# A change to a kernel

A Trainium2 kernel in raw Bass. Each change is traced through the code before it is run; then its result is given, and at the end why.

## The kernel

This version passes the check below. Parts that the changes do not touch are left out, as marked.

~~~python
from contextlib import ExitStack
import concourse.bass as bass
import numpy as np
from concourse import mybir
F32 = mybir.dt.float32
F32R = mybir.dt.float32r
ACT = mybir.ActivationFunctionType
ALU = mybir.AluOpType
AX = mybir.AxisListType
P = 128
EPS = 1e-5
ROPE_BASE = 10000.0
MATS = "qkvo"
KC = 4
T = 2
LAG = 13
WARM_START, WARM_X = 14, 14
LOW = 5
EARLY = 8
BY_ACT = 2
NE = 3
def stage_order(B):
    N = 2 * B
    places = {}
    def put(place, *step):
        places.setdefault(place, []).append(step)
    def weight_rows(place, rows, gap, lead):
        for n, row in enumerate(rows):
            put(place + gap * n - lead, "w_load", *row)
            put(place + gap * n, "w_high", *row)
            put(place + gap * n + LOW, "w_low", *row)
    def layer_rows(layer, m):
        return [(layer, m, c) for c in range(KC)]
    def spread(first, count, units):
        last = {}
        for n, unit in enumerate(units):
            place = first + n * count // len(units)
            put(place, *unit)
            last[unit[:4]] = place
        return last
    def project(m, i, t):
        return [("project", m, i, t, c) for c in range(KC)]
    def turns(last):
        for step, place in last.items():
            put(place + 5, "rope_high", *step[1:])
            put(place + 7, "rope_low", *step[1:])
            put(place + 7, "spill", *step[1:])
    def shares(*stretches):
        last = {}
        for first, count, units in stretches:
            last.update(spread(first, count, units))
        return last
    for i in range(-1, N):
        p, ahead = 48 * i, i + 2
        if 0 <= i < 4:
            n, h = 1 + i // 2, i % 2
            for c in range(KC):
                put(p + 20 if i == 0 else p - 14, "mod_load", n, h, c)
            for place, kind in ((30, "mod"), (31, "mod_copy"), (34, "mod_turn"), (35, "mod_add")):
                put(p + place, kind, n, h)
        if ahead < N + 2:
            late = {N: 26, N + 1: 14}.get(ahead, 0)
            steps = {2: (1, 3, 4, 8, 11), B + 1: (-3, 0, 1, 5, 8)}.get(ahead, (-13, -5, -4, 1, 5))
            for place, step in zip(steps, (("stats", ahead, 0), ("stats", ahead, 1), ("norm", ahead), ("scale", ahead, 0), ("scale", ahead, 1))):
                put(p + late + place, *step)
            x_place = p + late + (31 if ahead == B else 16)
            for half in range(2):
                put(x_place + 3 * half, "turn_x", ahead, half)
                put(x_place + 2 + 3 * half, "x_high", ahead, half)
                put(x_place + 4 + 3 * half, "x_low", ahead, half)
        if ahead < N:
            if ahead >= B:
                put(p - 10, "ctx_load", ahead)
                put(p + 6, "ctx_split", ahead)
            k, q, v = (project(m, ahead, 0) + project(m, ahead, 1) for m in "kqv")
            if ahead < B:
                turns(spread(p + 29, 13, k))
                spread(p + 66, 11, v)
            elif ahead == N - 1:
                turns(shares((p + 29, 7, k[:4]), (p + 60, 12, k[4:])))
                turns(shares((p + 46, 12, q[:4]), (p + 74, 10, q[4:])))
                shares((p + 96, 12, v[:4]), (p + 110, 14, v[4:]))
            else:
                turns(spread(p + 18, 11, k))
                if ahead == B:
                    spread(p + 46, 7, v)
                else:
                    spread(p + 29, 13, v)
            if ahead < N - 1:
                turns(spread(p + 42, 13, q))
        if i >= 1:
            put(p + 32, "res_load", i - 1)
            spread(p + 55, 9, [("project", "o", i - 1, t, c) for cs in (range(KC - 1), (KC - 1,)) for t in range(T) for c in cs])
            put(p + 66, "store", i - 1)
        if i == N - 1:
            put(p + 68, "res_load", i)
            for c in range(KC - 1):
                spread(p + (73, 81, 98)[c], 6, [("project", "o", i, t, c) for t in range(T)])
        if i == N - 1:
            for j, begins in enumerate(((28, 31, 34), (49, 56, 86))):
                for c in range(NE):
                    put(p + begins[c], "early", c, j)
        if i == B - 2:
            weight_rows(p + 6, layer_rows(1, "k"), 3, 8)
            weight_rows(p + 19, layer_rows(1, "q"), 3, 8)
            weight_rows(p + 31, layer_rows(1, "v"), 3, 8)
        if i == B:
            weight_rows(p + 66, layer_rows(1, "o"), 3, 8)
        if i == N - 2:
            weight_rows(p + 45, [("ffn", k, 0) for k in (0, 2, 4, 1, 3, 5, 6, 7)], 5, 15)
    for G in range(2 * N):
        for n, kind in ((24, "log"), (25, "max_split"), (30, "max_turn"), (31, "max_copy"), (32, "max_rows")):
            put(24 * G + n, kind, G)
    for quad in range(2, 4 * N):
        put(12 * quad - 20, "stack", "k", quad)
        put(12 * quad - 17, "stack", "q", quad)
    for G in range(2 * N):
        place = 3 * (8 * G + LAG + 8) + 2
        for n, kind in enumerate(("mix", "o_split", "o_low")):
            put(place + n, kind, G)
    rows = {m: layer_rows(0, m) for m in MATS}
    for c, row in enumerate(rows["o"]):
        put(4 * c + 4, "w_high", *row)
        put(4 * c + 4 + LOW, "w_low", *row)
    yield ("warm", WARM_START)
    yield ("ones",)
    for h in range(2):
        yield ("mod_load", 0, h, None)
        if h == 0:
            yield ("x_load", 0)
    for row in rows["k"]:
        yield ("w_load", *row)
    for row in rows["q"]:
        yield ("first_load", *row)
    for t in range(T):
        yield ("stats", 0, t)
    yield ("norm", 0)
    for t in range(T):
        yield ("scale", 0, t)
    def split(m, cs, after=None):
        for c in cs:
            yield ("w_high", *rows[m][c])
            yield ("w_low", *rows[m][c])
            if after:
                yield ("w_load", *rows[after][c])
    def rotated(m, t):
        for kind in ("rope_high", "rope_low", "spill"):
            yield (kind, m, 0, t)
    for h in range(2):
        yield ("mod", 0, h)
        yield ("mod_copy", 0, h)
        yield ("mod_turn", 0, h)
        yield ("mod_add", 0, h)
    yield from split("k", (0, 1))
    for half in range(2):
        yield ("turn_x", 0, half)
    for half in range(2):
        yield ("x_high", 0, half)
        yield ("x_low", 0, half)
    yield from split("k", (2, 3))
    yield ("warm", WARM_X)
    for row in rows["v"]:
        yield ("w_load", *row)
    yield from split("q", range(KC))
    early = [step for place in sorted(places) if place < -24 for step in places.pop(place)]
    turns_of_x = ("turn_x", "x_high", "x_low")
    yield from project("k", 0, 0)
    yield from (step for step in early if step[0] in ("stats", "norm"))
    yield from project("q", 0, 0)
    yield from (step for step in early if step[0] == "scale")
    yield from rotated("k", 0)
    yield from project("k", 0, 1)
    yield from rotated("q", 0)
    for quad in range(2):
        yield ("stack", "k", quad)
    yield from (step for step in early if step[0] in turns_of_x)
    yield from project("q", 0, 1)
    yield from rotated("k", 1)
    for quad in range(2):
        yield ("stack", "q", quad)
    yield from split("v", range(KC), "o")
    yield from rotated("q", 1)
    yield ("b1_load",)
    for place in sorted(place for place in places if place < 0):
        yield from places.pop(place)
    for t in range(T):
        yield from project("v", 0, t)
    HEADS = 16 * N
    for n in range(HEADS + LAG + 6):
        for part in range(3):
            if part == 0 and n < HEADS:
                yield ("scores", n)
            if part == 1 and n >= LAG and n - LAG < HEADS:
                yield ("weigh", n - LAG)
            if part == 2 and n < HEADS:
                yield ("total", n)
            for step in places.pop(3 * n + part, ()):
                yield step
    assert not places, places
    for t in range(T):
        yield ("project", "o", N - 1, t, KC - 1)
    yield ("store", N - 1)
def block_kernel(nc, x, condT, ctxT, lnT, lnb, attnT, w1T, b1, w2T, b2, cos, sin, pick, ident_in, x1, x2, out):
    B, L, D = x.shape
    H = 2 * pick.shape[1]
    HD = D // H
    HALF = HD // 2
    F = b1.shape[1] * P
    HG = H // 2
    FC = F // P
    ROWS = 3 * HD
    OH = 4
    MROWS = ROWS + 2
    N_ITEMS = 2 * B
    order = list(stage_order(B))
    kinds = {}
    nth = {}
    for step in order:
        kinds[step[0]] = kinds.get(step[0], 0) + 1
        nth[step] = kinds[step[0]]
    products, raw_turn = {}, {}
    for step in order:
        if step[0] == "project" and step[4] == KC - 1:
            products[step[1:4]] = len(products) + 1
    ropes = {}
    for m, i, t in products:
        if m in "qk":
            ropes[m, i, t] = len(ropes) + 1
    values, sums = {}, {}
    for m, i, t in products:
        if m == "v":
            values[i, t] = len(values) + 1
        if m == "o":
            sums[i, t] = len(sums) + 1
    NW = 4
    slot_loads, turn = [0] * NW, 0
    for step in order:
        if step[0] == "w_load":
            slot = turn % NW
            turn += 1
        elif step[0] == "mod_load" and step[1]:
            slot = step[3]
        else:
            continue
        slot_loads[slot] += 1
        raw_turn[step] = (slot, slot_loads[slot])
    raw_before, held = {}, {}
    for step in order:
        if step in raw_turn:
            slot = raw_turn[step][0]
            raw_before[step] = held.get(slot)
            held[slot] = step
    bank_users = []
    for step in order:
        if step[0] == "turn_x":
            bank_users.append(step)
        elif (step[0] == "project" and step[4] == 0) or step[0] in ("mod", "mod_turn", "early"):
            bank_users.append(step)
    bank_turn = {step: n for n, step in enumerate(bank_users)}
    NB = 3
    score_users = [step for step in order if step[0] in ("scores", "weigh", "max_turn", "mix")]
    score_turn = {step: n for n, step in enumerate(score_users)}
    NS = 5
    with ExitStack() as whole:
        turned = {m: nc.dram_tensor(f"{m}_turned", (2, D, 2, L), F32, kind="Internal").ap() for m in "qk"}
        def sem(name):
            return whole.enter_context(nc.semaphore(name))
        def keep(name, shape, dt=F32):
            return whole.enter_context(nc.sbuf_tensor(name, shape, dt))
        ident = keep("ident", [P, P])
        gb = keep("gb", [P, 3, 2 * KC, B])
        neg_half = keep("neg_half", [P, 4])
        w_hi, w_lo = (keep(f"w_{part}", [P, 4 * KC, D], F32R) for part in ("hi", "lo"))
        xx_hi, xx_lo = (keep(f"xx_{part}", [P, 2, KC, L], F32R) for part in ("hi", "lo"))
        res = keep("res", [P, T, D])
        b1_sb = keep("b1_sb", [P, F // P])
        x_out, b1_in = sem("x_out"), sem("b1_in")
        v_kept = [keep(f"v_kept{n}", [P, T, D]) for n in range(2)]
        def early_hidden(c):
            return v_kept[c // 2][:, c % 2, :]
        def hidden_row(k):
            c = k // 2
            if k % 2 == 0:
                return w1T[:, c * P:(c + 1) * P].rearrange("(k p) f -> p k f", p=P)
            return w2T[c * P:(c + 1) * P, :]
        def hidden_view(k, raw):
            return raw.rearrange("p (k f) -> p k f", k=KC) if k % 2 == 0 else raw
        w_split = sem("w_split")
        with ExitStack() as stage:
            def sb(name, shape, dt=F32):
                return stage.enter_context(nc.sbuf_tensor(name, shape, dt))
            w_raw = sb("w_raw", [P, NW, D])
            ln_b = sb("ln_b", [P, 3, 2 * KC])
            cond_sb = sb("cond_sb", [P, (KC + 1) * B])
            cos_sb = sb("cos_sb", [P, L])
            sin_sb = sb("sin_sb", [P, L])
            xn = sb("xn", [P, T, D])
            stats = sb("stats", [P, T, 6])
            mv = sb("mv", [P, T, 2])
            rstd_in = sb("rstd_in", [P, T])
            rstd = sb("rstd", [P, T])
            xT = sb("xT", [P, KC, L])
            (x_hi, ctx_hi), (x_lo, ctx_lo) = ([both[:, n, :, :] for n in range(2)] for both in (xx_hi, xx_lo))
            rope_c = [sb(f"rope_c{n}", [P, 2, L]) for n in range(2)]
            rope_s = sb("rope_s", [P, 2, L])
            NT = 2
            rot_hi, rot_lo = (sb(f"rot_{part}", [P, NT, 2, L], F32R) for part in ("hi", "lo"))
            NQ = 6
            qT = sb("qT", [MROWS, NQ, OH, L], F32R)
            kT = sb("kT", [MROWS, NQ, OH, L], F32R)
            NV = 3
# ... lines 312 to 318 left out
            NP = 9
# ... lines 320 to 322 left out
            def psum(name, n):
                return stage.enter_context(nc.psum_tensor(name, [P, n, 512], F32))
# ... lines 325 to 338 left out
            STACKS = {"q": 2, "k": 3}
# ... lines 340 to 356 left out
            def by_halves(w, row, m):
                if m not in ("q", "k"):
                    return w[:, row, :]
                return w[:, row, :].rearrange("p (s h d) -> p h s d", s=2, d=HALF)
            def bank(step):
                return bank_turn[step] % NB
# ... lines 363 to 381 left out
            def score_bank(step):
                return score_turn[step] % NS
            def scores_left(step):
                n = score_turn[step] - NS
                if n < 0:
                    return None
                old = score_users[n]
                return {"scores": total_done, "weigh": exp_done, "max_turn": maxes_copied, "mix": o_lo_done}[old[0]], nth[old]
            def sides(m, i):
                if m == "o":
                    return o_hi, o_lo
                if i < B and i % 2 == 0 or B <= i < N_ITEMS and m in "kv" or i == N_ITEMS + 1:
                    return ctx_hi, ctx_lo
                return x_hi, x_lo
            def x_users(i):
                before = i - 2 if i < B or i > N_ITEMS else i - 1
                readers = "qkv" if before < B else "q" if i <= N_ITEMS else "kv"
                return max(products[m, before, t] for m in readers for t in range(T))
            def raw_row(layer, m, c):
                if (layer, m) == (0, "q"):
                    return first_q[c], first_q_in[c], 16
                slot, loads = raw_turn["w_load", layer, m, c]
                return w_raw[:, slot, :], raw_in[slot], 16 * loads
            def raw_left(step):
                old = raw_before[step]
                if old is None:
                    return None
                if old[0] == "w_load":
                    return w_split, nth["w_low", *old[1:]]
                return mod_turned, nth["mod_turn", *old[1:3]]
            def x_ready(m, i, c):
                if m == "o":
                    return o_lo_done, 2 * i + c // 2 + 1
                half = c // 2
                if m in "kv" and i >= B:
                    return ctx_low_done, 2 * (i - B) + half + 1
                return x_low_done, nth["x_low", i, half]
            def last_use(m, layer, c):
                return nth["project", m, layer * B + B - 1, 1, c]
            def rot_free(n):
                m, i, t = list(ropes)[n - 1 - NT]
                return spilled[m][t], 32 * (i + 1)
            def attention_tensor(eng):
                for step in order:
# ... lines 426 to 506 left out
                    elif kind == "max_turn":
                        G = step[1]
# ... lines 509 to 513 left out
                    elif kind == "weigh":
                        n = step[1]
                        quad, j = divmod(n, OH)
                        if n % HG == 0:
                            G = n // HG
# ... lines 519 to 525 left out
                    elif kind == "mix":
                        G = step[1]
# ... lines 528 to 541 left out
            def attention_scalar(eng):
# ... lines 543 to 545 left out
                for step in order:
# ... lines 547 to 585 left out
                    elif kind == "x_high":
# ... lines 587 to 591 left out
                        eng.activation(sides("q", i)[0][:, ks, :], xT[:, ks, :], ACT.Copy).then_inc(x_hi_done, 1)
                    elif kind == "ctx_split":
                        i = step[1]
                        eng.wait_ge(ctx_in, 16 * (i - B + 1))
# ... lines 596 to 606 left out
                    elif kind == "max_copy":
                        G = step[1]
# ... lines 609 to 613 left out
                    elif kind == "max_rows":
                        G = step[1]
# ... lines 616 to 634 left out
                    elif kind == "log":
                        G = step[1]
# ... lines 637 to 647 left out
                    elif kind == "o_split":
                        G = step[1]
# ... lines 650 to 656 left out
            def attention_vector(eng):
# ... lines 658 to 660 left out
                for step in order:
# ... lines 662 to 749 left out
                    elif kind == "max_split":
                        G = step[1]
# ... lines 752 to 762 left out
                    elif kind == "o_low":
                        G = step[1]
# ... lines 765 to 783 left out
            def attention_gpsimd(eng):
                eng.wait_ge(constants_set, 1)
                for step in order:
# ... lines 787 to 793 left out
                    elif kind == "x_low":
# ... lines 795 to 798 left out
                        eng.tensor_tensor(lo[:, ks, :], xT[:, ks, :], hi[:, ks, :].bitcast(F32), ALU.subtract).then_inc(x_low_done, 1)
                    elif kind == "ctx_split":
                        i = step[1]
                        for half in range(2):
# ... lines 803 to 820 left out
                def load_x(i):
                    layer, b = divmod(i, B)
                    if i:
                        eng.wait_ge(x_turned, nth["turn_x", i - 1, 1])
                    if layer:
                        eng.wait_ge(x_out, 16 * (i - B + 1))
                    eng.dma_start(xn[:, :, :], (x, x1, x2)[layer][b].rearrange("(t p) d -> p t d", p=P)).then_inc(x_in, 16)
# ... lines 828 to 911 left out
        with ExitStack() as stage:
            def sb(name, shape, dt=F32):
                return stage.enter_context(nc.sbuf_tensor(name, shape, dt))
            U = 4 * P
            UT = U // P
            NU = B * L // U
            PER = U // L
            PAIRS = FC // 2
            W_PLACE = {1: 0, 2: 1, 4: 2, 5: 3, 6: 4, 7: 5, 3: 6}
            X_PLACE = {n: n - 1 for n in range(1, 8)}
            PRODUCTS = ((1, 2, 5, 6), (7,), (4, 3))
            BANK = {5: 1, 3: 1, 2: 2}
            OPENS = (1, 5, 2)
            X_ORDER = (1, 2, 3, 7, 5, 6, 4)
            NX = len(X_ORDER)
            WF = 2 * P
            cw_hi, cw_lo = ([sb(f"cw_{part}{n}", [P, 7 * WF], F32R) for n in range(2)] for part in ("hi", "lo"))
            s_sb = sb("s_sb", [P, 4, WF])
            NR = 4
# ... lines 931 to 941 left out
            def factors(part, kept):
                return [[kept[:, n // 2, 2 * (n % 2):2 * (n % 2) + 2, :] if s == 0 and n < 4 else sb(f"xf_{part}{s}{n}", [P, 2, L], F32R)
                         for n in range(7)] for s in range(2)]
            xf_hi, xf_lo = factors("hi", xx_hi), factors("lo", xx_lo)
            NH = 3
# ... lines 947 to 950 left out
            ps_y = stage.enter_context(nc.psum_tensor("ps_y", [P, UT, 512], F32))
            ps_h = stage.enter_context(nc.psum_tensor("ps_h", [P, 4, 512], F32))
# ... lines 953 to 962 left out
            def down_row(c):
                return 2 * c + 1 if 2 * c + 1 < EARLY else c + EARLY // 2 if c + EARLY // 2 < 4 * KC else 2 * (c + EARLY // 2 - 4 * KC)
            def up_place(c):
                n = c - EARLY // 2
                return divmod(n, 3) if n < 6 else (1, n - 6) if n < 9 else (0, n - 9)
            def up_row(c):
                if 2 * c < EARLY:
                    return w_hi[:, 2 * c, :], w_lo[:, 2 * c, :]
                buffer, n = up_place(c)
                cols = slice(n * D, (n + 1) * D)
                return cw_hi[buffer][:, cols], cw_lo[buffer][:, cols]
            def row_of(k):
                if k % 2 == 0:
                    return up_row(k // 2)
                return w_hi[:, down_row(k // 2), :], w_lo[:, down_row(k // 2), :]
            def factor_buffer(p):
                return (p + 1) % 2
            def pair_raw(p, n):
                return 2 * FC - EARLY + 2 * p + n
            def hidden_order():
                ahead = EARLY
                def next_x(u, first):
                    if u == NU:
                        return []
                    halves = [(j, half) for j in range(PER) for half in range(2)]
                    steps = [(place, ("norm", u, j)) for j, place in enumerate((2, 6))]
                    steps += [(place, ("scale", u, j)) for j, place in enumerate((3, 7))]
                    steps += [(place, ("turn", u, *jh)) for jh, place in zip(halves, (4, 5, 8, 9))]
                    steps += [(place, ("factor_low", u, n)) for n, place in enumerate((8, 9, 11, 12, 13, 14, 15))]
                    steps += [(place, ("factor", u, n)) for n, place in enumerate((6, 7, 10, 11, 12, 13, 14))]
                    if first == 0:
                        steps = [(place + (place < 10) - (step[0].startswith("factor") and step[2] == NX - 1), step) for place, step in steps]
                    return steps
# ... lines 996 to 998 left out
                for c in range(NE, FC):
                    if c == FC - 2:
                        yield ("weights", 0)
                    yield ("up", c)
                    while ahead < min(EARLY + 2 * (c - NE) + 4, 2 * FC):
                        yield ("split", ahead)
                        ahead += 1
                    for done in range(NE) if c == NE else (c - 1,) if c < FC - 1 else ():
                        yield ("down", 0, done)
# ... lines 1008 to 1033 left out
            def bank(p, n):
                return BANK[n] if n in BANK else 3 * (p % 2)
            def ups(p, n):
                return FC - NE + 7 * p + n
            def chunk_up(c):
                return c - NE + 1
            def gelus(a):
                if a < FC:
                    return a + 1
                p, n = divmod(a - FC, 2)
                return FC + 3 * p + 2 + n
            def downs(a):
                u, c = divmod(a, FC)
                if c == FC - 1:
                    return y_done, UT * (u + 1)
                return down_done, a + 1 - u
            def turned(u, j, half):
                return 2 * (PER * (u - 1) + j) + half + 1
            def hidden_tensor(eng):
                ahead = pairs_begun = 0
                for step in hidden:
                    if step[0] == "turn":
                        u, j, half = step[1:]
                        n = turned(u, j, half)
                        ahead = n
                        if n > 1:
                            eng.wait_ge(fx_full, n - 1)
# ... lines 1061 to 1081 left out
                    elif step[0] == "products":
# ... lines 1083 to 1091 left out
                        for n in PRODUCTS[part]:
                            if n == 2 and p:
                                eng.wait_ge(c_done, 3 * p - 2)
                            if n == 2 and ahead:
                                eng.wait_ge(fx_full, ahead)
                            if n == 5:
                                eng.wait_ge(*((c_done, 3 * p) if p else (gelu_done, FC)))
# ... lines 1099 to 1129 left out
            def weights_free(p):
                return ups(p - 2, 7) if p >= 2 else chunk_up(FC - 1) if p else chunk_up(FC - 4)
            def split_free(k):
                if k % 2 == 0:
                    c = k // 2
                    return max((chunk_up(old) for old in range(EARLY // 2, c) if up_place(old) == up_place(c)), default=0)
                row = down_row(k // 2)
                return chunk_up(row // 2) if NE <= row // 2 < EARLY // 2 else 0
            def hidden_scalar(eng):
                def round_hidden(a):
                    if a >= NH:
                        eng.wait_ge(*downs(a - NH))
                    eng.activation(h_hi[a % NH][:, :], h_sb[a % 2][:, :], ACT.Copy).then_inc(h_hi_done, 1)
                def copy_sum(p, n):
                    eng.wait_ge(up_done, ups(p, (1, 4, 5)[n]))
                    eng.activation(u_sb[n][:, :], ps_h[:, bank(p, 1), 0:L], ACT.Copy).then_inc(u_copied, 1)
                def second_chunk(p):
                    a = FC + 2 * p + 1
                    c = a % FC
                    eng.wait_ge(c_done, 3 * p + 3)
                    eng.activation(h_sb[1][:, :], h_sb[1][:, :], ACT.Gelu, bias=b1_sb[:, c:c + 1]).then_inc(gelu_done, 1)
                    eng.wait_ge(gelu_done, gelus(a))
                    round_hidden(a)
# ... lines 1153 to 1224 left out
            def factor_of(n):
                return (xb[0][0], xb[0][1], xb[1][1], t_sb, xb[1][0], t_sb, xb[0][1])[n]
            def factor_ready(u, n):
                if n < 3:
                    return fx_full, turned(u, *((0, 0), (0, 1), (1, 1))[n])
                return t_done, 4 * (u - 1) + n - 2
            def hidden_vector(eng):
                eng.memset(half_sb[:, :], -0.5).then_inc(half_set, 1)
                def rest_of_hidden(a):
                    eng.wait_ge(h_hi_done, a + 1)
                    eng.tensor_tensor(h_lo[a % NH][:, :], h_sb[a % 2][:, :], h_hi[a % NH][:, :].bitcast(F32),
                                      ALU.subtract).then_inc(h_lo_done, 1)
# ... lines 1237 to 1308 left out
                def residual(u, j):
                    eng.wait_ge(fres_in[j], 16 * (u + 1))
                    for t in range(j * T, (j + 1) * T):
                        eng.tensor_tensor(f_res[t], f_res[t], b2_sb[:, :], ALU.add).then_inc(b2_added, 1)
# ... lines 1313 to 1355 left out
                def load_residual(u):
                    if u in (0, NU - 1):
                        eng.wait_ge(x_out, 16 * N_ITEMS)
                    for j in range(PER):
                        into = res if j == 0 else f_more
                        if u == 0 and j:
                            eng.wait_ge(gelu_done, NE)
                        eng.dma_start(into[:, :, :], x2[u * PER + j].rearrange("(t p) d -> p t d", p=P)).then_inc(fres_in[j], 16)
                def load_x(u, j):
                    n = PER * (u - 1) + j
                    if n:
                        eng.wait_ge(fx_turned, 2 * n)
                    else:
                        eng.wait_ge(gelu_done, 2)
                    if u == NU - 1:
                        eng.wait_ge(x_out, 16 * N_ITEMS)
                    eng.dma_start(xn[:, :, :], x2[u * PER + j].rearrange("(t p) d -> p t d", p=P)).then_inc(fx_in, 16)
                def load_row(n):
                    k = n + EARLY if n < 2 * FC - EARLY else 2 * ((n - (2 * FC - EARLY)) % FC ^ 1)
                    if n >= NR:
                        old = n - NR
                        if old < 2 * FC - EARLY:
                            eng.wait_ge(f_split, old + 1)
                        else:
                            eng.wait_ge(cw_lo_done, 3 * ((old - (2 * FC - EARLY)) // 2 + 1))
                    eng.dma_start(hidden_view(k, raw[n % NR][:, :]), hidden_row(k)).then_inc(fraw_in[n % NR], 16)
# ... lines 1382 to 1419 left out
def rope_tables(length, half):
    inv_freq = (1.0 / np.float32(ROPE_BASE) ** (np.arange(half, dtype=np.float32) / np.float32(half))).astype(np.float32)
    ang = np.arange(length, dtype=np.float32)[None, :] * np.tile(inv_freq, P // half)[:, None]
    by = (2 * half) ** -0.25
    return (np.cos(ang) * by).astype(np.float32), (np.sin(ang) * by).astype(np.float32)
def kernel(x, cond_1024, ctx_1024, L0_xcond_ln1_w, L0_xcond_ln1_b, L0_xcond_ln2_w, L0_xcond_ln2_b,
# ... lines 1426 to 1430 left out
    B, L, D = a["x"].shape
# ... lines 1432 to 1438 left out
    arrays = {
# ... lines 1440 to 1451 left out
        "pick": np.tile(np.eye(D // (2 * half) // 2, dtype=np.float32), (2, 1)),
# ... lines 1453 to 1456 left out
    ins = [nc.dram_tensor(f"in_{n}", v.shape, mybir.dt.from_np(v.dtype), kind="ExternalInput").ap() for n, v in arrays.items()]
    x1, x2 = (nc.dram_tensor(n, (B, L, D), F32, kind="Internal").ap() for n in ("x_after_self", "x_after_cross"))
    out = nc.dram_tensor("out_y", (B, L, D), F32, kind="ExternalOutput").ap()
# ... lines 1460 to 1463 left out
~~~

## The check

Each version is built for the chip and then run in the instruction-level simulator with its race detector on. The run must end, and the outputs must be finite and agree with the reference within bounds. A version can fail by a data race, a semaphore race, a deadlock, NaN or inf, wrong values, a read of memory that it has not written, or a refusal by the build. The simulator fills memory that was never written with NaN and refuses most reads of bytes that still belong to an earlier tile.

## Change 1, to the kernel above

~~~diff
--- before.py
+++ after.py
@@ -63,7 +63,7 @@
             steps = {2: (1, 3, 4, 8, 11), B + 1: (-3, 0, 1, 5, 8)}.get(ahead, (-13, -5, -4, 1, 5))
             for place, step in zip(steps, (("stats", ahead, 0), ("stats", ahead, 1), ("norm", ahead), ("scale", ahead, 0), ("scale", ahead, 1))):
                 put(p + late + place, *step)
-            x_place = p + late + (31 if ahead == B else 16)
+            x_place = p + late + (31 if ahead == B else 18 if B < ahead < N else 16)
             for half in range(2):
                 put(x_place + 3 * half, "turn_x", ahead, half)
                 put(x_place + 2 + 3 * half, "x_high", ahead, half)
@@ -71,7 +71,7 @@
         if ahead < N:
             if ahead >= B:
                 put(p - 10, "ctx_load", ahead)
-                put(p + 6, "ctx_split", ahead)
+                put(p + 9, "ctx_split", ahead)
             k, q, v = (project(m, ahead, 0) + project(m, ahead, 1) for m in "kqv")
             if ahead < B:
                 turns(spread(p + 29, 13, k))
@@ -82,12 +82,9 @@
                 shares((p + 96, 12, v[:4]), (p + 110, 14, v[4:]))
             else:
                 turns(spread(p + 18, 11, k))
-                if ahead == B:
-                    spread(p + 46, 7, v)
-                else:
-                    spread(p + 29, 13, v)
+                spread(*((p + 42, 9, v) if ahead == B else (p + 42, 13, v)))
             if ahead < N - 1:
-                turns(spread(p + 42, 13, q))
+                turns(spread(*((p + 42, 13, q) if ahead < B else (p + 50, 10, q) if ahead == B else (p + 29, 13, q))))
         if i >= 1:
             put(p + 32, "res_load", i - 1)
             spread(p + 55, 9, [("project", "o", i - 1, t, c) for cs in (range(KC - 1), (KC - 1,)) for t in range(T) for c in cs])
@@ -103,7 +100,7 @@
         if i == B - 2:
             weight_rows(p + 6, layer_rows(1, "k"), 3, 8)
             weight_rows(p + 19, layer_rows(1, "q"), 3, 8)
-            weight_rows(p + 31, layer_rows(1, "v"), 3, 8)
+            weight_rows(p + 28, layer_rows(1, "v"), 3, 8)
         if i == B:
             weight_rows(p + 66, layer_rows(1, "o"), 3, 8)
         if i == N - 2:
~~~

### Trace

1. The diff, in order.
 - `x_place`: for B < ahead < N the steps turn_x, x_high and x_low move from p+16 to p+18. Touches a PSUM bank, `xT`, `x_hi`/`x_lo`.
 - `ctx_split`: p+6 to p+9. Touches `ctx_hi`/`ctx_lo`, `ctx_low_done`.
 - v of item B: (p+46, 7) to (p+42, 9). v of later middle items: (p+29, 13) to (p+42, 13).
 - q of item B: (p+42, 13) to (p+50, 10). q of later middle items: (p+42, 13) to (p+29, 13). Rope, spill and `rot` slots follow.
 - v rows of layer 1: `weight_rows(p + 31` to `p + 28`. Touches `w_raw` slots, `w_hi`/`w_lo`.

2. Frame. Every engine walks the same `order`, and the printed counts (`nth`, `products`, `ropes`, `bank_turn`, `raw_turn`) are rebuilt from it. A wait on a step earlier in `order` cannot close a cycle; a wait on a later step needs inspection. B is not printed. If B-2 were 0..3, layer-1 k loads would meet `mod_load` slots freed only at that item's `mod_turn`, on p+34, after k itself is due. The passing version would not survive that, so B-2 is taken as at least 4 and the mod steps lie outside the changed region. B is even by the parity in `sides`.

3. x for B < ahead < N. turn_x lies on 18 and 21, x_high on 20 and 23, x_low on 22 and 25. Is q still after them? Middle q starts on 29, and `x_ready` asks for x_low half 0 (22), then half 1 (25). For ahead = N-1, q starts on 46. Item B: x_low on 35 and 38, q on 50. Every producer precedes its reader.

4. Does x_high overwrite an x still being read? `x_users(i)` for B < i < N gives before = i-1, readers "q". Item B+1: q of B has its last unit on 50+70//8 = 58, which is p'+10 in the next item's frame; x_high is on p'+20. Middle: last q on 29+91//8 = 40, p'-8. For i = B the readers are "qkv" of B-1, whose v ends on p+18+77//8 = p+27, before x_high on p+33. Item N: q of N-1 ends p+83 in its own frame, p'+35, and x_high is on p'+44. The lifetime holds.

5. ctx_split on p+9 against readers of the old ctx. Item B+1: v of B ends on 42+63//8 = 49, p'+1. Middle: v ends on 42+91//8 = 53, p'+5. Both precede p'+9. For item B the old content is item B-2, whose v ended near p-21. v remains the last kv product after k, as before, so a wait on either the last or both means the same thing. k starts on 18 (29 for N-1), after the split. `ctx_load` for the next item, p'-10 = p+38, follows the split. The wait lines inside ctx_split are partly left out.

6. v weight rows, i = B-2. High steps on 28, 31, 34, 37; low on 33, 36, 39, 42; loads on 20, 23, 26, 29. Do they overwrite layer-0 v rows in use? `last_use("v", 0, c)` is item B-1, t=1: units on p+23, 24, 26, 27. All precede 28. Readers: v of B has c0 on 42 and c3 on 42+27//8 = 45; lows are 33 and 42. Closed.

7. Raw slots. The v loads reuse the q row slots, and `raw_left` gives `w_split, nth["w_low", ...]` of q, on 24, 27, 30, 33. So loads on 20, 23, 26, 29 wait on later steps (one place later in the old version, four now). Could the loading queue close a cycle? The q load c3 is also on 20, but `weight_rows` for q runs first, so it precedes v load c0. q low c0..c3 need loads on 11, 14, 17, 20, all earlier. Transfers possibly held behind v load c2 or c3: stack k on 28, spill of k t0 on 29, stack q on 31, `res_load` on 32. Stacks on 28 and 31 serve a quad used on 48. `rot_free` for k t0 (27) and k t1 (32) names spills of q of B-1, on 5 and 12. `res_load` feeds o on 55. None is needed by place 33, so the wait resolves.

8. PSUM banks, NB = 3; user n needs the release of n-3. Middle item: X0 18, k0 18, X1 21, k1 23, q0 29, q1 35, v0 42, v1 48, o0 55, o1 58. At 18, turn_x is put before k, so the order is as listed. k1 follows X0 (x_high 20). q0 follows k0 (last 22, rope_high 27, rope_low 29, put before q on 29). q1 follows X1 (23). v0 follows k1 (rope 32/34). v1 follows q0 (last 33, rope 38/40). o0 follows q1 (45/47). o1 follows v0. All are earlier.

9. Item B: v0 and k0 on 18 (old v first), v1 and k1 on 23, X0 31, X1 34, V0 42, V1 46, Q0 50, Q1 55, O0 55, O1 58. k1 follows v0, ended on 22. X0 follows k0 (27/29). V0 follows k1 (32/34). V1 follows X0 (33). Q0 follows X1 (36). Q1 follows V0, ended on 45. O0 follows V1, ended on 49. O1 on 58 follows Q0: last unit 53, rope_high 58, put before o. Suppose the release came with rope_low on 60: would that hang? Q1's last unit on 58 precedes O1, weigh on 58 also precedes it, and total on 59 needs scores on 57. No step before 60 in the visible order needs TensorE work after O1. The exact release in `bank_left` is left out, but both readings proceed.

10. Ropes. Middle: highs 27, 32, 38, 45, spills 29, 34, 40, 47. `rot_free` asks n-2: 29 before 38, 34 before 45. Item B: q highs 58 and 63 against k spills 29 and 34. Numbering follows product order, which remains k then q.

11. DRAM `turned`, two slots by item. Middle q now spills on 40; the slot's former readers, stack q of item ahead-2, lie on p-17, -5, 7, 19. Earlier again. Stack q of the item itself starts on p+79, after spills on 47 or, for B, 65. The wait lines of spill are left out.

12. v slots. v of middle items moves later, safer for item i-1's mix, which ends on p+41. v of B moves from 46 to 42, still after 41. Use begins after p+96, so the later v is in time.

13. Weighing. No new operand, shape or buffer appears; only order changes, and every traced dependence points back or resolves. The riskiest new access is v's layer-1 rows on 28, closed by `last_use` at 27; the next is O1's bank behind Q0. The forecast is a pass, with remaining risk in the unseen wait lines.

Verdict before the run: it passes the check (chance of passing: 86 in 100).

### Result

The version passed the check. It also gave the right result on a Trainium2 chip.

## Why change 1 passed

A near version deadlocked:

~~~text
DeadlockException: Deadlock detected!
simulate(): machine quiescent with 15 timeline(s) still parked — deadlock:
  Core 0: DVE waits for PE, PE waits for DVE.
  Core 0: DVE is stuck at I-18909 (EventSemaphore, just before kernel.py:727): product_done (Sem140) is 124 and must be >= 125. PE I-5994 (Matmult, kernel.py:487) would add 1, but comes 2 instructions after I-5992, where PE is stuck; 131 more instructions would add to it.
  Core 0: PE is stuck at I-5992 (Matmult, kernel.py:487): w_split (Sem102) is 27 and must be >= 28. DVE I-18912 (TensorTensor, kernel.py:701) would add 1, but comes 2 instructions after I-18909, where DVE is stuck; 12 more instructions would add to it.
[cut]
~~~

From that version to this one:

~~~diff
--- before.py
+++ after.py
@@ -83,5 +83,5 @@
             else:
                 turns(spread(p + 18, 11, k))
-                spread(*((p + 41, 9, v) if ahead == B else (p + 42, 13, v)))
+                spread(*((p + 42, 9, v) if ahead == B else (p + 42, 13, v)))
             if ahead < N - 1:
                 turns(spread(*((p + 42, 13, q) if ahead < B else (p + 50, 10, q) if ahead == B else (p + 29, 13, q))))
@@ -101,5 +101,5 @@
             weight_rows(p + 6, layer_rows(1, "k"), 3, 8)
             weight_rows(p + 19, layer_rows(1, "q"), 3, 8)
-            weight_rows(p + 30, layer_rows(1, "v"), 3, 8)
+            weight_rows(p + 28, layer_rows(1, "v"), 3, 8)
         if i == B:
             weight_rows(p + 66, layer_rows(1, "o"), 3, 8)
~~~

The spot where the two versions differ is item B's value projection against the layer-1 v rows. `order` is one list that every printed attention loop walks, so a projection whose `product_done` DVE waits for at that same step must stand after the `w_low` of its row. That rule comes from the code and the message.

Here `weight_rows(p + 28, ...)` with `LOW = 5` puts the four `w_low` steps on 33, 36, 39, 42. `(p + 42, 9, v)` puts t=0 on 42, 43, 44, 45. Row 3 is split on 42 and read on 45.

In the near version `p + 30` puts the last `w_low` on 44. `(p + 41, 9, v)` puts c=3 on 44 as well. `put` keeps insertion order, and the projection is put earlier in the same trip, so it comes first in `order`.

The message fits. PE waits for `w_split` 28: 16 layer-0 lows plus k, q and v of layer 1 make 28, so the missing one is v row 3. DVE stands ahead of that subtraction, waiting for `product_done` 125, which PE would raise two instructions after its stop. Likely that is DVE taking v of item B, t=0; its lines are left out. Counting products gives 8B-3 for that one, so B = 16.

By the places, either moved number alone would restore the order; not run.

The trace in hindsight. The forecast was right. Step 6 decided it: v "c0 on 42 and c3 on 42+27//8 = 45" against "lows are 33 and 42". Step 13 ranked the overwrite at 28 highest, whereas the near run broke on the low part arriving late.

Step 4 is false in "q of N-1 ends p+83 in its own frame, p'+35": 74+30//4 is 81, so p'+33, still before 44.

Step 2 is false for B-2 = 0 in "layer-1 k loads would meet `mod_load` slots": those k loads stand on -2 to 7, before `mod_load` on 20. The count of 125 gives B = 16, so its conclusion holds.

Steps 5, 9 and 11 left unseen wait lines open; the pass shows no fault there in this run.

To carry over. When projections and weight splits are moved in one shared step order, compare each row's `w_low` place with its first `project` place, and at equal places check which is put first.
